# A change to a kernel

A Trainium2 kernel in raw Bass. Each change is traced through the code before it is run; then its result is given, and at the end why.

## The inputs

From the reference program:

~~~python
kernel_name = 'mk_hybrid_d1_jaxref_r8_64d692'
~~~

The reference program's inputs, by name, type and shape:

~~~text
L0_attn_a_x: float32 [16, 256, 128]
L0_attn_a_wq: float32 [128, 128]
L0_attn_a_bq: float32 [128]
L0_attn_a_wk: float32 [128, 128]
L0_attn_a_bk: float32 [128]
L0_attn_a_wv: float32 [128, 128]
L0_attn_a_bv: float32 [128]
L0_attn_a_wo: float32 [128, 128]
L0_attn_a_bo: float32 [128]
L0_attn_b_W_qkv: float32 [128, 384]
L0_attn_b_b_qkv: float32 [384]
L0_attn_b_W_proj: float32 [128, 128]
L0_attn_b_b_proj: float32 [128]
L0_ffn_Wr: float32 [128, 8]
L0_ffn_Wg: float32 [8, 128, 512]
L0_ffn_Wu: float32 [8, 128, 512]
L0_ffn_Wd: float32 [8, 512, 128]
~~~

## The kernel

This version passes the check below. Parts that the changes do not touch are left out, as marked.

~~~python
from contextlib import ExitStack
import concourse.bass as bass
from concourse import mybir
F32 = mybir.dt.float32
BF16 = mybir.dt.bfloat16
I32 = mybir.dt.int32
ALU = mybir.AluOpType
ACT = mybir.ActivationFunctionType
AX_X = mybir.AxisListType.X
P = 128
B, T, D = 16, 256, 128
H, HD = 16, 8
NBLK = B * T // P
TERMS = 6
ROWS = TERMS * HD
E, HID = 8, 512
HB = HID // P
G = 2
GBLK = NBLK // G
NT = 2 * GBLK + E - 1
CST_DESC, CST_TILE, CST_HEAD, CST_TRIU = 0, E, E + NT, E + NT + P
CST_COLS = CST_TRIU + P
TILES = G * NT
# ... lines 24 to 28 left out
RING = 3
RSQRT_MAGIC = float(0x5F3759DF)
def after(eng, sem, value):
    if isinstance(value, int) and value <= 0:
        return
    eng.wait_ge(sem, value)
class Layer:
    pass
def build(nc, A, out):
    with ExitStack() as ctx:
# ... lines 39 to 48 left out
        psO = [psum("psO0"), psum("psO1")]
        psM = psum("psM")
# ... lines 51 to 61 left out
        xT = [sb(f"xT{r}", [P, T]) for r in range(RING)]
# ... lines 63 to 88 left out
        wr = sb("wr", [P, E])
        xn = sb("xn", [P, NBLK, D])
        gb = [pT[:].rearrange("p a (b c) -> p (a b) c", c=D), xn[:]]
# ... lines 92 to 94 left out
        xnT = [sb(f"xnT{i}", [P, 4 * P]) for i in range(4)]
        lg = sb("lg", [P, GBLK, E])
# ... lines 97 to 100 left out
        counts = sb("counts", [P, 2 * P])
# ... lines 102 to 104 left out
        slot = [sb(f"slot{g}", [P, 2, GBLK], I32) for g in range(G)]
# ... lines 106 to 117 left out
        xg = [dram(f"xg{g}", (NT * P, D)) for g in range(G)]
        eo = [dram(f"eo{g}", (NT * P, D)) for g in range(G)]
# ... lines 120 to 129 left out
        s_ln = [sem("s_ln0"), sem("s_ln1"), sem("s_ln2"), sem("s_ln3")]
# ... lines 131 to 138 left out
        r_sem = {n: sem("R_" + n) for n in ["xn", "T_ps", "T", "lg_ps", "lg", "d12", "e12", "pickb", "cnt_ps", "cnt",
                                            "slots", "x"]}
        r_scat = [sem(f"R_scat{g}") for g in range(G)]
        r_gat = [[sem(f"R_gat{g}{q}") for q in range(4)] for g in range(G)]
        f_sem = {n: sem("F_" + n) for n in ["T_ps", "xT", "gu", "silu", "h", "hT_ps", "hTa", "hTb", "y_ps", "y"]}
        f_ld = [sem(f"F_ld{i}") for i in range(2)]
        f_st = [sem(f"F_st{i}") for i in range(2)]
# ... lines 146 to 166 left out
        LA = layer("A", True)
        LB = layer("B", False)
# ... lines 169 to 171 left out
        def pe_setup(pe, L):
# ... lines 173 to 175 left out
            for o in range(2):
                last = nc.tensor.matmul(psM[:, o:o + 1], L.b_perm[0:1, o, :], ones_row[0:1, 0:1],
                                        start=(o == 0), stop=True, skip_group_check=True)
            last.then_inc(s["bcol_ps"], 1)
        def pe_step(pe, L, j, c, P_, V_, S_, T_, O_):
# ... lines 181 to 184 left out
            def pv_quad(b, r, q):
# ... lines 186 to 188 left out
                for kb in range(2):
                    for i in range(4):
# ... lines 191 to 198 left out
                        last = nc.tensor.matmul(psO[q // 2][32 * i:32 * i + 32, o0 + dst[0]:o0 + dst[1]],
                                                vp[r][:, kb, h, :], pT[:, h % 8, src[0]:src[1]],
                                                start=(kb == 0), stop=(kb == 1), skip_group_check=True)
                last.then_inc(s["PV"], 1)
            def out_transposes(qb):
                for q in range(4):
                    last = nc.tensor.transpose(psN[:, q * P:(q + 1) * P], oT[:, q, qb * P:(qb + 1) * P], ident[:])
                last.then_inc(s["tO_ps"], 1)
# ... lines 207 to 212 left out
            def max_transposes(b, u):
                for qb in range(2):
                    src = mxu if L.causal else mx3
                    last = nc.tensor.transpose((psM, psN)[u][0:8, qb * P:(qb + 1) * P], src[:, u, qb, :], ident[:])
                last.then_inc(s["mT"], 1)
            for h in range(H):
# ... lines 219 to 221 left out
                def scores(half):
                    ps, q_, k_ = psS[par], qst[rS], kst[rS]
                    q0 = slice(half * P, half * P + P)
                    n = P if L.causal and half == 0 else T
                    c0 = (P if L.causal else T) * half
                    return nc.tensor.matmul(ps[:, c0:c0 + n], q_[r64, t, q0], k_[r64, t, 0:n],
                                            start=(half == 0), stop=True, skip_group_check=True)
                def scores_t(half):
                    ps, q_, k_ = psT[1 - par], qst[rT], kst[rT]
                    q0 = P if L.causal and half == 1 else 0
                    c0 = T * half
# ... lines 233 to 264 left out
                if h == 1 and S_ and not L.causal:
# ... lines 266 to 271 left out
                    for u in range(2):
                        last = nc.tensor.matmul(psM[0:8, 2 * H + u:2 * H + u + 1],
                                                prow[0:1, 2, 8 * u:8 * u + 8], ones_row[0:1, 0:1],
                                                start=False, stop=True, skip_group_check=True)
                    last.then_inc(s["bc_ps"], 1)
                if h == (2 if L.causal else 3) and P_:
# ... lines 278 to 285 left out
                    for k in range(2):
                        last = nc.tensor.transpose(psM[:, k * P:(k + 1) * P], xs[:, k, :], ident[:])
                    last.then_inc(s["xT_ps"], 1)
                if h == 5 and P_:
                    after(pe, s["xT"], j + 1)
                    for o in range(2):
                        last = nc.tensor.matmul(psM[:, o * T:(o + 1) * T], L.w_perm[:, o, :], xT[rP][:],
                                                start=(o == 0), stop=True, skip_group_check=True)
                    last.then_inc(s["qk_ps"], 1)
                if h == 12 and V_:
# ... lines 296 to 300 left out
                    else:
                        after(pe, s["qk"], 2 * B)
                    after(pe, s["v"], bS)
                    for k in range(2):
                        last = nc.tensor.matmul(psM[:, k * P:(k + 1) * P], xT[rS][:, k * P:(k + 1) * P],
                                                L.w_in[:, 2, :], start=(k == 0), stop=True, skip_group_check=True)
                    last.then_inc(s["v_ps"], 1)
                if h == 14 and P_ and not L.causal:
                    after(pe, s["col"], 4 * j + 2)
                    after(pe, s["v"], bS + 1)
                    after(pe, s["bc"], 2 * (j - 1))
                    nc.tensor.matmul(psM[:, 0:T], head_ones, absq[:],
                                     start=True, stop=True, skip_group_check=True).then_inc(s["qsum_ps"], 1)
                if h == 15 and P_ and not L.causal:
                    after(pe, s["col"], 4 * j + 4)
                    after(pe, s["qsum"], j + 1)
                    for i in range(4):
                        last = nc.tensor.transpose(psM[0:1, i * P:(i + 1) * P], st[:, i:i + 1], ident[:])
                    last.then_inc(s["row_ps"], 1)
                if h == 4 and O_:
                    after(pe, s["oT"], 2 * bO + 2)
                    if T_:
                        after(pe, s["m2"], 2 * (bT + 1))
# ... lines 324 to 330 left out
                if h == 9 and S_:
                    after(pe, s["mxu"] if L.causal else s["mx"], 2 * bS + 1 if L.causal else 16 * bS + 8)
                    after(pe, s["qk"], 2 * (j + 1) if P_ else 2 * B)
                    after(pe, s["v"], bS)
                    if not L.causal:
                        after(pe, s["bc"], 2 * (j - 1))
# ... lines 337 to 346 left out
        def act_setup(act, L):
            act.wait_ge(L.s["bcol_ps"], 1)
            nc.scalar.activation(L.b_col[:], psM[:, 0:2], ACT.Copy).then_inc(L.s["bcol"], 1)
            act.wait_ge(L.s["bcol"], 1)
        def act_step(act, L, j, c, P_, V_, S_, T_, O_):
# ... lines 352 to 361 left out
            def high_max(b, u, ring):
                after(act, s["mT"], 2 * b + u + 1)
                after(act, s["mscr"], 16 * (2 * b + u))
                if L.causal:
                    nc.scalar.activation(mrow[0:8, 0, :], (psM, psN)[u][0:8, 0:T], ACT.Copy).then_inc(s["m1"], 1)
                else:
                    after(act, s["bc"], 2 * (b + 1))
                    nc.scalar.activation(mrow[0:8, 0, :], (psM, psN)[u][0:8, 0:T], ACT.Identity,
                                         bias=neg_shift[ring][0:8, u:u + 1]).then_inc(s["m1"], 1)
            def evac_oT(b, half):
                after(act, s["PV"], 4 * b + 2 * half + 2)
                after(act, s["tO_ps"], 2 * b)
                nc.scalar.activation(oT[:, 2 * half:2 * half + 2, :], psO[half][:].rearrange("p (a t) -> p a t", a=2),
# ... lines 375 to 379 left out
            for h in range(H):
# ... lines 381 to 384 left out
                if h == (3 if L.causal else 4) and P_:
                    after(act, s["xT_ps"], j + 1)
                    after(act, s["v_ps"], j - 2)
                    nc.scalar.activation(xT[rP][:], psM[:, 0:T], ACT.Copy).then_inc(s["xT"], 1)
                if h in (6, 7) and P_:
                    after(act, s["qk_ps"], j + 1)
                    after(act, s["split"], 4 * j)
                    if not L.causal:
                        after(act, s["col"], 4 * j)
                    for o in (h - 6,):
                        nc.scalar.activation(qk[:, o, :], psM[:, o * T:(o + 1) * T], ACT.Identity,
# ... lines 396 to 404 left out
                if T_:
# ... lines 406 to 408 left out
                    if L.causal:
                        nc.scalar.activation(pT[:, g % 8, 0:cols], psT[g % 2][:, 0:cols], ACT.Exp,
                                             scale=float(HD) ** -0.5).then_inc(s["exp"], 1)
                    else:
                        i = POS[g]
                        r = (c - 3) % 3
                        nc.scalar.activation(pT[:, g % 8, 0:cols], psT[g % 2][:, 0:cols], ACT.Exp,
                                             scale=scb[r][:, 0, i:i + 1],
                                             bias=scb[r][:, 1, i:i + 1]).then_inc(s["exp"], 1)
                if h in (9, 12) and P_ and L.causal:
                    split_copy(h // 12)
                if h == 8 and P_ and not L.causal:
# ... lines 421 to 423 left out
                if h in (4, 10, 11) and P_ and not L.causal:
# ... lines 425 to 427 left out
                    src = (qk[:, 0, :], qk[:, 1, :], xT[rP][:])[i - 1]
                    if i == 3:
                        after(act, s["xT"], j + 1)
# ... lines 431 to 442 left out
        def dve_step(dve, L, j, c, P_, V_, S_, T_, O_):
# ... lines 444 to 446 left out
            C_ = not L.causal and 0 <= j - 1 < B
# ... lines 448 to 453 left out
            def low_max(b, u, ring):
                after(dve, s["m1"], 2 * b + u + 1)
                shift = 0.0 if L.causal else neg_shift[ring][0:8, u:u + 1]
                nc.vector.scalar_tensor_tensor(out=mrow[0:8, 1, :], in0=(psM, psN)[u][0:8, 0:T], scalar=shift,
                                               in1=mrow[0:8, 0, :], op0=ALU.add,
                                               op1=ALU.subtract).then_inc(s["m2"], 1)
            def normalise(qb):
# ... lines 461 to 465 left out
                nc.vector.tensor_tensor(out=on[:].rearrange("p (h c) -> p h c", c=HD), in0=o4[:, :, 0:HD],
                                        in1=rden[:].unsqueeze(2).to_broadcast([P, H, HD]),
                                        op=ALU.mult).then_inc(s["on"], 1)
            def residual(qb):
                after(dve, s["y"], 2 * bO + qb + 1)
                after(dve, s["xb"], bO + 1)
                blk = x[:, bass.ds(2 * bO + qb, 1), :]
                nc.vector.tensor_tensor(out=blk, in0=blk, in1=psN[:, P:2 * P].unsqueeze(1),
                                        op=ALU.add).then_inc(s["x1"], 1)
            for h in range(H):
                if L.causal and ((h == 8 and S_) or (h == 0 and T_)):
# ... lines 477 to 481 left out
                if S_:
# ... lines 483 to 485 left out
                    if h % 8 == 0:
                        if L.causal:
# ... lines 488 to 490 left out
                    n = 3 if L.causal else 2
# ... lines 492 to 494 left out
                if h == 0 and P_:
                    after(dve, s["xT_ps"], j)
                    for k in range(2):
                        blk = 2 * j + k
                        ins = nc.vector.tensor_scalar(xs[:, k, :].unsqueeze(1), x[:, bass.ds(blk, 1), :],
                                                      mean_rstd[:, bass.ds(blk, 1), 0:1].rearrange("p a b -> p (a b)"),
                                                      mean_rstd[:, bass.ds(blk, 1), 1:2].rearrange("p a b -> p (a b)"),
# ... lines 502 to 516 left out
                if h == 1 and S_ and not L.causal:
                    r = (c - 2) % 3
                    after(dve, s["bc_ps"], j - 1)
                    after(dve, s["exp"], 16 * (j - 5) + 16)
                    nc.vector.tensor_copy(scb[r][:].rearrange("p a h -> p (a h)"),
                                          psM[:, 0:2 * H]).then_inc(s["bc"], 1)
                    nc.vector.tensor_copy(neg_shift[r][:], psM[0:8, 2 * H:2 * H + 2]).then_inc(s["bc"], 1)
                if h == 14 and P_ and not L.causal:
                    after(dve, s["qsum_ps"], j + 1)
                    after(dve, s["row_ps"], j)
                    nc.vector.tensor_reduce(st[:, 0:1], psM[:, 0:T], AX_X, ALU.max).then_inc(s["qsum"], 1)
                if h == 15 and P_ and not L.causal:
                    after(dve, s["row_ps"], j + 1)
                    after(dve, s["pool"], PCH * j)
                    for i, op in enumerate((ALU.max, ALU.add, ALU.max)):
                        for u in range(2):
                            src = psM[0:1, i * P:(i + 1) * P].rearrange("p (a u t i) -> p u a t i", a=2, u=2, i=HD)
# ... lines 534 to 537 left out
                    nc.vector.tensor_reduce(row[0:1, 48:49], psM[0:1, 3 * P:4 * P], AX_X,
                                            ALU.max).then_inc(s["row"], 1)
                if h == 11 and P_ and L.causal:
# ... lines 541 to 543 left out
                if h == 13 and V_:
                    after(dve, s["v_ps"], bS + 1)
                    after(dve, s["PV"], 4 * (bS - 2))
                    for k in range(2):
                        ins = nc.vector.tensor_tensor(
                            out=vp[rS][:, k, :, 0:HD], in0=psM[:, k * P:(k + 1) * P].rearrange("p (h c) -> p h c", c=HD),
# ... lines 550 to 553 left out
                if h == 14 and P_ and L.causal:
# ... lines 555 to 559 left out
        def pool_step(pool, L, j, c, P_, V_, S_, T_, O_):
            s = L.s
            bT = j - 3
            if L.pool_hook:
                L.pool_hook(pool, j, 0)
# ... lines 565 to 571 left out
            if not L.causal and 0 <= j - 1 < B:
                S2, C, NC, KK, V, W, SH, Y = (prow[0:1, i, :] for i in range(8))
                q_row, fro, k_col = (row[0:1, 16 * i:16 * i + 16] for i in range(3))
                inf_x = row[0:1, 48:49].to_broadcast([1, H])
# ... lines 576 to 585 left out
                after(pool, s["bc_ps"], j - 1)
                for n, (o, a, b_, op) in enumerate(ops):
                    if n > 0:
                        after(pool, s["pool"], PCH * (j - 1) + n)
# ... lines 590 to 595 stand in the diff
                after(pool, s["scr_w"], 96 * j)
                for n, (o, a, b_, op) in enumerate(((part[:, :, 0, :], qk[:], nothing, ALU.add),
                                                    (rest[:], qk[:], part[:, :, 0, :], ALU.subtract),
                                                    (part[:, :, 1, :], rest[:], nothing, ALU.add),
# ... lines 600 to 603 left out
            if not L.causal:
                L.pool_hook(pool, j, H)
            if L.causal and T_:
                for h in range(H):
                    after(pool, s["exp"], 16 * bT + h + 1)
# ... lines 609 to 611 left out
                    if L.pool_hook:
                        L.pool_hook(pool, j, h + 1)
        def sp_step(sp, L, j, c, P_, V_, S_, T_, O_):
            s = L.s
            bS, bT = j - 2, j - 3
            def max_rows(b, u, r):
                after(sp, s["m2"], 2 * b + u + 1)
# ... lines 619 to 627 left out
            stack = 0 <= j - 1 < B
            b, r = j - 1, (c - 1) % 3
            if stack:
# ... lines 631 to 637 left out
                sp.dma_start(scr_part[1, :, 0:3:2, :], k3[:, 0:1, :].to_broadcast([P, 2, T])).then_inc(s["scr_w"], 16)
# ... lines 639 to 657 left out
        def pipeline(step, eng, L):
            def flags(j):
                return [0 <= j < B] + [0 <= j - d < B for d in (2, 2, 3, 4)]
            for j in range(B + 4):
                step(eng, L, j, j % 3, *flags(j))
        def dve_ln_stats(dve, lo, hi, done):
            for k in range(lo, hi):
                ins = nc.vector.bn_stats(bn6[:, k, :], x[:, k, :])
            link(ins)
            for k in range(lo, hi):
                ins = nc.vector.bn_aggr(mean_rstd[:, k, :], bn6[:, k, :])
            link(ins)
            dve_ln_root(lo, hi, done)
        def dve_ln_root(lo, hi, done):
            ve, y, a = (nwt[:, i, lo:hi] for i in range(3))
            link(nc.vector.tensor_scalar(ve, mean_rstd[:, lo:hi, 1], EPS, None, ALU.add))
            rsqrt(ve, y, a)
            nc.vector.tensor_copy(mean_rstd[:, lo:hi, 1], y).then_inc(done, 1)
# ... lines 676 to 682 left out
        def tiles_done(p, count):
            return 16 * ((count + 1 - p) // 2)
        def ffn_over(eng, l):
            eng.wait_ge(f_sem["y"], TILES * (l + 1))
            for i in range(2):
                eng.wait_ge(f_st[i], tiles_done(i, TILES * (l + 1)))
        def layer_over(eng, L):
            s = L.s
            for name, count in (("x1", 2 * B), ("y", 2 * B), ("exp", 16 * B), ("PV", 4 * B), ("oT", 2 * B),
# ... lines 692 to 699 stand in the diff
                    ins = nc.vector.bn_stats(bn6[:, k, :], x[:, k, :])
                if h == 7:
                    link(ins)
            elif h < 10:
                for k in range(lo + 8 * (h - 8), lo + 8 * (h - 7)):
                    ins = nc.vector.bn_aggr(mean_rstd[:, k, :], bn6[:, k, :])
                link(ins)
            elif h == 10:
                dve_ln_root(lo, lo + GBLK, done)
                dve.wait_ge(done, times)
        def dve_tokens(dve, n, lo, hi):
            for k in range(lo, hi):
                nc.vector.tensor_scalar(xn[:, k, :], x[:, k, :], mean_rstd[:, k, 0:1], mean_rstd[:, k, 1:2],
                                        ALU.subtract, ALU.mult).then_inc(r_sem["xn"], 1)
        def pe_tokens(pe, n, i):
            g, r = n % G, r_sem
            pe.wait_ge(r["xn"], GBLK * n + 4 * i + 4)
            if i > 0:
                pe.wait_ge(r["T"], 4 * n + i)
            for m in range(4):
                last = nc.tensor.transpose(psM[:, m * P:(m + 1) * P],
                                           xn[:, g * GBLK + 4 * i + m, :], ident[:])
            last.then_inc(r["T_ps"], 1)
        def pe_logits(pe, n, i):
            g, r = n % G, r_sem
# ... lines 725 to 745 stand in the diff
            after(act, r["lg_ps"], 4 * (n - 1) + i + 1)
            nc.scalar.activation(xnT[i][:], psM[:], ACT.Copy).then_inc(r["T"], 1)
        def act_weights(act, n):
# ... lines 749 to 768 stand in the diff
            w = wgt[g]
            shape = [P, GBLK, E]
# ... lines 771 to 780 stand in the diff
                link(nc.vector.tensor_tensor(out=ea[:], in0=lg[:], in1=wide(v12[:, i, :]), op=ALU.is_equal))
                link(nc.vector.tensor_tensor(out=ea[:], in0=ea[:], in1=desc, op=ALU.mult))
                link(nc.vector.tensor_reduce(slotf[:, 0, :], ea[:], AX_X, ALU.max))
                link(nc.vector.tensor_tensor(out=pick[i][:], in0=desc, in1=wide(slotf[:, 0, :]), op=ALU.is_equal))
            if stage == 0:
                link(nc.vector.scalar_tensor_tensor(out=lg[:], in0=pick[0][:], scalar=-1e38, in1=lg[:],
                                                    op0=ALU.mult, op1=ALU.add))
            if stage == 1:
# ... lines 789 to 792 left out
            if stage == 2:
# ... lines 794 to 798 left out
            cnt = counts[:, P:2 * P].rearrange("p (k e) -> p k e", e=E)
            pre = counts[:, 0:P].rearrange("p (k e) -> p k e", e=E)
            a, b = ea, eb
            end = pc[:, 1, :]
            if stage == 3:
                link(nc.vector.tensor_copy(ea[:], cnt))
# ... lines 805 to 808 left out
            if stage == 4:
# ... lines 810 to 813 left out
            if stage == 5:
                link(nc.vector.tensor_copy(pc[:, 0, :], pci[:, 0, :]))
                c, d = 0, 1
                for sh in (1, 2, 4):
                    nc.vector.tensor_copy(pc[:, d, 0:sh], pc[:, c, 0:sh])
                    link(nc.vector.tensor_tensor(out=pc[:, d, sh:], in0=pc[:, c, sh:], in1=pc[:, c, :E - sh], op=ALU.add))
                    c, d = d, (2 if d == 1 else 1)
                link(nc.vector.tensor_tensor(out=pc[:, 3, :], in0=end, in1=pc[:, 0, :], op=ALU.subtract))
            if stage == 6:
                link(nc.vector.tensor_tensor(out=b[:], in0=a[:], in1=cnt, op=ALU.subtract))
# ... lines 824 to 829 left out
            if stage == 7:
                tile0 = cst[0:1, CST_TILE:CST_TILE + NT]
                link(nc.vector.tensor_tensor(out=cmpt[:], in0=end[0:1].unsqueeze(1).to_broadcast([1, NT, E]),
                                             in1=tile0.unsqueeze(2).to_broadcast([1, NT, E]), op=ALU.is_le))
                link(nc.vector.tensor_reduce(tef[:], cmpt[:], AX_X, ALU.add))
# ... lines 835 to 862 stand in the diff
            nc.vector.scalar_tensor_tensor(out=blk, in0=gb[0][:, bass.ds(2 * k + i, 1), :], scalar=w,
                                           in1=blk, op0=ALU.mult, op1=ALU.add).then_inc(r_sem["x"], 1)
        def dve_combine_0(dve, l, k):
            n = 2 * l + 1
            dve_add_expert(n, k, 0)
            dve.wait_ge(r_sem["x"], 2 * GBLK * (n - 1) + 2 * k + 1)
            dve_add_expert(n, k, 1)
        def dve_combine_1(dve, n, q):
            dve.wait_ge(r_gat[1][q], 16 * 8 * (n // G + 1))
            for i in range(2):
                for k in range(4 * q, 4 * q + 4):
                    blk = x[:, GBLK + k, :]
# ... lines 875 to 892 stand in the diff
            f, n0 = f_sem, l * TILES
# ... lines 894 to 899 stand in the diff
            if live(k, 0):
                e = pe.value_load(te[0:1, k:k + 1], min_val=0, max_val=(E - 1) * HID)
                after(pe, f["xT"], n0 + k + 1)
                after(pe, f["silu"], n0 + k - 1)
                after(pe, f["h"], n0 + k - 1)
                nc.tensor.matmul(psS[p][:], xTt[p][:], wg[:, bass.ds(e, HID)], start=True, stop=True)
                nc.tensor.matmul(psT[p][:], xTt[p][:], wu[:, bass.ds(e, HID)],
                                 start=True, stop=True).then_inc(f["gu"], 1)
            if live(k, 1):
# ... lines 909 to 914 stand in the diff
                        hb = 2 * half_ + m
                        last = nc.tensor.transpose(psO[half_][:, m * P:(m + 1) * P],
                                                   hh[1 - p][:, hb * P:(hb + 1) * P], ident[:])
                    last.then_inc(f["hT_ps"], 1)
            if live(k, -2):
                e = pe.value_load(te[0:1, k - 2:k - 1], min_val=0, max_val=(E - 1) * HID)
                after(pe, f["hTa"], n0 + k - 1)
                after(pe, f["hTb"], n0 + k - 1)
                after(pe, f["y"], n0 + k - 2)
                for hb in range(HB):
                    last = nc.tensor.matmul(psN[:, 0:P], hT[p][:, hb, :], wd[:, bass.ds(e + hb * P, P)],
                                            start=(hb == 0), stop=(hb == HB - 1))
                last.then_inc(f["y_ps"], 1)
        def act_tile(act, l, k, p):
            f, n0 = f_sem, l * TILES
            def tokens(t, p):
                after(act, f["T_ps"], n0 + t + 1)
                after(act, f["gu"], n0 + t - 1)
                nc.scalar.activation(xTt[p][:], psM[:, 0:P], ACT.Copy).then_inc(f["xT"], 1)
# ... lines 934 to 937 left out
            if live(k, 0):
                after(act, f["gu"], n0 + k + 1)
                after(act, f["h"], n0 + k - 1)
                nc.scalar.activation(sg[p][:], psS[p][:], ACT.Silu).then_inc(f["silu"], 1)
            if live(k, -1):
                after(act, f["hT_ps"], 2 * (n0 + k) - 1)
                after(act, f["y_ps"], n0 + k - 2)
                nc.scalar.activation(hT[1 - p][:, 0:2, :], psO[0][:, 0:2 * P].rearrange("p (a c) -> p a c", a=2),
                                     ACT.Copy).then_inc(f["hTa"], 1)
        def dve_tile(dve, l, k, p):
            f, n0 = f_sem, l * TILES
            if live(k, -1):
                after(dve, f["hT_ps"], 2 * (n0 + k))
                after(dve, f["y_ps"], n0 + k - 2)
                nc.vector.tensor_copy(hT[1 - p][:, 2:4, :],
                                      psO[1][:, 0:2 * P].rearrange("p (a c) -> p a c", a=2)).then_inc(f["hTb"], 1)
            if live(k, 0):
                after(dve, f["silu"], n0 + k + 1)
                after(dve, f["hT_ps"], 2 * (n0 + k - 1))
                nc.vector.tensor_tensor(out=hh[p][:], in0=sg[p][:], in1=psT[p][:], op=ALU.mult).then_inc(f["h"], 1)
            if live(k, -2):
                after(dve, f["y_ps"], n0 + k - 1)
                after(dve, f_st[p], 8 * (n0 + k - 2 - p))
                nc.vector.tensor_copy(ysb[p][:], psN[:, 0:P]).then_inc(f["y"], 1)
        def sp_tile(sp, l, k, p, g_load, g_store):
            f, n0 = f_sem, l * TILES
            if k == 0:
                for t in range(2):
                    after(sp, f["T_ps"], n0)
                    sp.dma_start(xin[t][:], xg[0][t * P:(t + 1) * P, :]).then_inc(f_ld[t], 16)
            if live(k, 2):
                row0 = (k + 2 - g_load * NT) * P
                after(sp, f["T_ps"], n0 + k + 1)
                sp.dma_start(xin[p][:], xg[g_load][row0:row0 + P, :]).then_inc(f_ld[p], 16)
            if live(k, -2):
                row0 = (k - 2 - g_store * NT) * P
                after(sp, f["y"], n0 + k - 1)
                sp.dma_start(eo[g_store][row0:row0 + P, :], ysb[p][:]).then_inc(f_st[p], 16)
# ... lines 976 to 983 left out
        def sp_ffn(sp, l):
            def dispatched(g):
                sp.wait_ge(r_scat[g], 16 * 2 * GBLK * (l + 1))
            dispatched(0)
            if l > 0:
                for g in range(G):
                    for q in range(4):
                        sp.wait_ge(r_gat[g][q], 16 * 8 * l)
            for k in range(TILES + 2):
                if k == NT - 2:
# ... lines 994 to 1009 stand in the diff
            if j in (3, 4):
                w, name = ((wg, "L0_ffn_Wg"), (wu, "L0_ffn_Wu"))[j - 3]
                sp.dma_start(w[:].rearrange("p (e h) -> p e h", e=E)[:, experts, :],
                             A[name].rearrange("e c h -> c e h")[:, experts, :]).then_inc(s_wffn, 16)
# ... lines 1014 to 1017 left out
            if j == 6:
                done = LB.s["w"] if point < 2 else LB.s["w_vo"]
                lo, hi = point * D, (point + 1) * D
                w = A["L0_attn_b_W_proj"] if point == 3 else A["L0_attn_b_W_qkv"][:, lo:hi]
                b = A["L0_attn_b_b_proj"] if point == 3 else A["L0_attn_b_b_qkv"][lo:hi]
                sp.dma_start(LB.w_in[:, point, :], w).then_inc(done, 16)
                row_ = b.rearrange("(a n) -> a n", a=1)
                sp.dma_start(LB.b_in[0:1, point, :] if point < 2 else LB.b_wide[:, point - 2, :],
# ... lines 1026 to 1056 stand in the diff
                    if h == 0:
                        pe.wait_ge(L.s["v"], B)
                    pe_tokens(pe, n + 1, h // 2)
                if j == 19 and h in (3, 6, 9):
                    if h == 3:
                        pe.wait_ge(L.s["oT"], 2 * B - 1)
                    pe_logits(pe, n + 1, h // 3 - 1)
                if l == 0 and j == 19 and h == 10:
                    pe.wait_ge(r_sem["slots"], 2)
                    pe_setup(pe, LB)
# ... lines 1067 to 1075 stand in the diff
                if l == 0 and j == 19 and h == 14:
                    act_setup(act, LB)
            return hook
        def dve_beside(l):
            n = 2 * l
            def hook(dve, j, h):
                if l == 0 and j == 1 and h == 15:
                    dve.wait_ge(s_xrest, 16)
                    dve_ln_stats(dve, 4, GBLK, s_lnA)
# ... lines 1085 to 1090 left out
                    nc.vector.memset(half[0:1, 1, :], 1.5).then_inc(s_half, 1)
                    dve.wait_ge(s_cst, 16)
                    nc.vector.memset(onesb[:], 1.0).then_inc(s_half, 1)
                    nc.vector.tensor_copy(triu[:], cst[:, CST_TRIU:CST_TRIU + P]).then_inc(s_half, 1)
                if l == 1 and (j, h) in ((3, 7), (4, 7), (5, 7), (6, 0)):
# ... lines 1096 to 1116 stand in the diff
                        dve.wait_ge((LA, LB)[l].s["x1"], NBLK - 4)
                        dve_ln_stats(dve, GBLK, NBLK - 4, s_ln[n + 1])
                        dve.wait_ge(s_ln[n + 1], 1)
                    else:
                        dve_tokens(dve, n + 1, GBLK, NBLK - 4)
                if l == 0 and j == 18 and h == 15:
                    dve_setup(dve, LB)
            return hook
# ... lines 1125 to 1130 stand in the diff
            if i < 3:
                for h in ((0, 1, 2, 3, 4), (5, 6, 7, 8), (9, 10))[i]:
                    dve_ln_at(dve, h, 0, s_lnB, 1)
        @block.sync
        def _(sp):
            sp.dma_start(x[:, 0:4, :], x_dram[:, 0:4, :]).then_inc(s_xin, 16)
            load_layer(sp, LA, [A["L0_attn_a_w" + c] for c in "qkvo"], [A["L0_attn_a_b" + c] for c in "qkvo"])
            sp.dma_start(x[:, 4:, :], x_dram[:, 4:, :]).then_inc(s_xrest, 16)
            sp.dma_start(cst[:], A["const"]).then_inc(s_cst, 16)
            pipeline(sp_step, sp, LA)
            sp_ffn(sp, 0)
            pipeline(sp_step, sp, LB)
            sp_ffn(sp, 1)
            sp.wait_ge(r_sem["x"], 2 * GBLK * 3)
            sp.dma_start(out_dram[:, 0:GBLK, :], x[:, 0:GBLK, :]).then_inc(s_out, 16)
            for q in range(4):
                lo = GBLK + 4 * q
                sp.wait_ge(r_sem["x"], 2 * GBLK * 3 + 8 * (q + 1))
                sp.dma_start(out_dram[:, lo:lo + 4, :], x[:, lo:lo + 4, :]).then_inc(s_out, 16)
            sp.wait_ge(s_out, 16 * 5)
        @block.gpsimd
        def _(pool):
# ... lines 1153 to 1162 left out
                ins = nc.gpsimd.memset(kst[r][:], -1.0)
            for r in range(RING):
                nc.gpsimd.memset(vp[r][:], 0.0).then_inc(s_mset, 1)
            pool.wait_ge(s_mset, RING)
# ... lines 1167 to 1189 stand in the diff
                    pipeline(act_step, act, LB)
        @block.vector
        def _(dve):
            nc.vector.memset(ones_row[:], 1.0).then_inc(s_const_dve, 1)
            dve.wait_ge(s_xin, 16)
            dve_ln_stats(dve, 0, 4, s_lnA)
            dve.wait_ge(s_lnA, 1)
            dve.wait_ge(s_const, 4)
            nc.vector.tensor_copy(identb[:], ident[:]).then_inc(s_const_dve, 1)
            dve_setup(dve, LA)
# ... lines 1200 to 1215 stand in the diff
                dve_combine_1(dve, 3, q)
        @block.tensor
        def _(pe):
            pe.wait_ge(s_const, 4)
            pe_setup(pe, LA)
            pipeline(pe_step, pe, LA)
            for l in range(2):
# ... lines 1223 to 1230 stand in the diff
def constants():
    import numpy as np
    c = np.zeros((P, CST_COLS), np.float32)
    c[:, CST_DESC:CST_DESC + E] = E - np.arange(E)
    c[:, CST_TILE:CST_TILE + NT] = P * np.arange(NT)
# ... lines 1236 to 1261 left out
~~~

## The check

Each version is built for the chip and then run in the instruction-level simulator with its race detector on. The run must end, and the outputs must be finite and agree with the reference within bounds. A version can fail by a data race, a semaphore race, a deadlock, NaN or inf, wrong values, a read of memory that it has not written, or a refusal by the build. The simulator fills memory that was never written with NaN and refuses most reads of bytes that still belong to an earlier tile.

## Change 1, to the kernel above

~~~diff
--- before.py
+++ after.py
@@ -590,6 +590,8 @@
                     if n == 6:
                         after(pool, s["seed"], 2 * j)
                     nc.gpsimd.tensor_tensor(out=o, in0=a, in1=b_, op=op).then_inc(s["pool"], 1)
+            if not L.causal:
+                L.pool_hook(pool, j, 1)
             if not L.causal and P_:
                 nothing = zero[:, 0:1].unsqueeze(2).to_broadcast([P, 2, T])
                 after(pool, s["qk"], 2 * (j + 1))
@@ -692,8 +694,9 @@
                                 ("onT", 2 * B), ("stack", 64 * B), ("mrow", 64 * B), ("v", B), ("split", 4 * B),
                                 ("pT", 16 * B)):
                 eng.wait_ge(s[name], count)
-        logit_bank = [psM, psO[0]]
-        count_bank = [psM, psO[1]]
+        def logit_bank(g, i):
+            return psO[0] if g == 1 and i < 3 else psM
+        ROUTE_LN, ROUTE_XN, ROUTE_T, ROUTE_LG, ROUTE_PICK, ROUTE_CNT, ROUTE_SLOT = 1, 2, 3, 4, 5, 7, 8
         def dve_ln_at(dve, h, lo, done, times):
             if h < 8:
                 for k in (lo + 2 * h, lo + 2 * h + 1):
@@ -725,21 +728,27 @@
             pe.wait_ge(r["T"], 4 * n + (4 if g == 0 else i + 1))
             for m in range(4):
                 k = 4 * i + m
-                last = nc.tensor.matmul(logit_bank[g][:, E * k:E * k + E], xnT[i][:, m * P:(m + 1) * P], wr[:],
+                last = nc.tensor.matmul(logit_bank(g, i)[:, E * k:E * k + E], xnT[i][:, m * P:(m + 1) * P], wr[:],
                                         start=True, stop=True, skip_group_check=True)
             last.then_inc(r["lg_ps"], 1)
         def pe_counts(pe, n):
-            g, r = n % G, r_sem
+            r = r_sem
             pe.wait_ge(r["pickb"], n + 1)
             rhs = pickb[:].rearrange("p k e -> p (k e)")
-            ps = count_bank[g]
+            ps = psM
             nc.tensor.matmul(ps[:, 0:P], triu[:], rhs, start=True, stop=True, skip_group_check=True)
             nc.tensor.matmul(ps[:, P:2 * P], onesb[:], rhs, start=True, stop=True,
                              skip_group_check=True).then_inc(r["cnt_ps"], 1)
-        def pe_route(pe, n):
-            pe_tokens(pe, n, 3)
-            pe_logits(pe, n, 3)
-            pe_counts(pe, n)
+        def pe_route(pe, l, k):
+            n, free = 2 * l + 1, l * TILES + k + 1
+            if k in (ROUTE_T, ROUTE_LG, ROUTE_CNT):
+                pe.wait_ge(f_sem["xT"], free)
+            if k == ROUTE_T:
+                pe_tokens(pe, n, 3)
+            if k == ROUTE_LG:
+                pe_logits(pe, n, 3)
+            if k == ROUTE_CNT:
+                pe_counts(pe, n)
         def act_tokens(act, n, i):
             r = r_sem
             act.wait_ge(r["T_ps"], 4 * n + i + 1)
@@ -749,20 +758,41 @@
             r = r_sem
             act.wait_ge(r["d12"], n + 1)
             nc.scalar.activation(e1[:], v12[:, 2, :], ACT.Exp).then_inc(r["e12"], 1)
-        def act_route(act, n):
-            act_tokens(act, n, 3)
-            act_weights(act, n)
+        def act_route(act, l, k):
+            if k == ROUTE_T:
+                act_tokens(act, 2 * l + 1, 3)
+            if k == ROUTE_CNT:
+                act_weights(act, 2 * l + 1)
         def dve_counts(dve, n):
             r = r_sem
             dve.wait_ge(r["cnt_ps"], n + 1)
-            nc.vector.tensor_copy(counts[:], count_bank[n % G][:, 0:2 * P]).then_inc(r["cnt"], 1)
+            nc.vector.tensor_copy(counts[:], psM[:, 0:2 * P]).then_inc(r["cnt"], 1)
             dve.wait_ge(r["cnt"], n + 1)
-        def dve_route(dve, n):
-            for stage in (0, 1, 2):
-                dve_route_part(dve, n, stage)
-            dve_counts(dve, n)
-            for stage in range(3, 8):
-                dve_route_part(dve, n, stage)
+        def dve_logits(dve, n, lo, hi, count):
+            r = r_sem
+            dve.wait_ge(r["lg_ps"], 4 * n + hi)
+            c0, c1 = 4 * E * lo, 4 * E * hi
+            nc.vector.tensor_copy(lg[:].rearrange("p k e -> p (k e)")[:, c0:c1],
+                                  logit_bank(n % G, hi - 1)[:, c0:c1]).then_inc(r["lg"], 1)
+            dve.wait_ge(r["lg"], count)
+        def dve_route(dve, l, k):
+            n = 2 * l + 1
+            if k == ROUTE_LN:
+                dve_ln_stats(dve, NBLK - 4, NBLK, s_ln[n])
+                dve.wait_ge(s_ln[n], 2)
+            if k == ROUTE_XN:
+                dve_tokens(dve, n, NBLK - 4, NBLK)
+            if k == ROUTE_LG:
+                dve_logits(dve, n, 3, 4, 3 * l + 3)
+            if k == ROUTE_PICK:
+                dve_route_part(dve, n, 0)
+                dve_route_part(dve, n, 1)
+            if k == ROUTE_CNT:
+                dve_counts(dve, n)
+            if k == ROUTE_SLOT:
+                dve_route_part(dve, n, 2)
+            if ROUTE_SLOT < k <= ROUTE_SLOT + 5:
+                dve_route_part(dve, n, k - ROUTE_SLOT + 2)
         def dve_route_part(dve, n, stage):
             g = n % G
             r = r_sem
@@ -771,10 +801,6 @@
             desc = cst[:, CST_DESC:CST_DESC + E].unsqueeze(1).to_broadcast(shape)
             def wide(a):
                 return a.unsqueeze(2).to_broadcast(shape)
-            if stage == 0:
-                dve.wait_ge(r["lg_ps"], 4 * (n + 1))
-                nc.vector.tensor_copy(lg[:].rearrange("p k e -> p (k e)"), logit_bank[g][:, 0:P]).then_inc(r["lg"], 1)
-                dve.wait_ge(r["lg"], n + 1)
             if stage < 2:
                 i = stage
                 link(nc.vector.tensor_reduce(v12[:, i, :], lg[:], AX_X, ALU.max))
@@ -835,28 +861,32 @@
                 link(nc.vector.tensor_scalar(tef[:], tef[:], float(E - 1), float(HID), ALU.min, ALU.mult))
                 nc.vector.tensor_copy(te[:, g * NT:(g + 1) * NT], tef[:]).then_inc(r["slots"], 1)
                 nc.vector.tensor_copy(slot[g][:], slotf[:]).then_inc(r["slots"], 1)
-        def pool_scatter(pool, n, pairs):
-            g = n % G
-            if pairs[0] == 0:
+        def pool_scatter(pool, n, pair):
+            g, k, i = n % G, pair // 2, pair % 2
+            if pair == 0:
                 pool.wait_ge(r_sem["slots"], 2 * (n + 1))
-            for pair in pairs:
-                k, i = pair // 2, pair % 2
-                nc.gpsimd.indirect_dma_start(
-                    xg[g], bass.IndirectOffsetOnAxis(ap=slot[g][:, i, k:k + 1], axis=0),
-                    xn[:, g * GBLK + k, :], None).then_inc(r_scat[g], 16)
-        def pool_gather(pool, n, quarters):
-            g = n % G
-            if quarters[0] == 0:
-                for i in range(2):
-                    pool.wait_ge(f_st[i], tiles_done(i, NT * (n + 1)))
+            nc.gpsimd.indirect_dma_start(
+                xg[g], bass.IndirectOffsetOnAxis(ap=slot[g][:, i, k:k + 1], axis=0),
+                xn[:, g * GBLK + k, :], None).then_inc(r_scat[g], 16)
+        def pool_gather(pool, n, pair):
+            g, k, i = n % G, pair // 2, pair % 2
+            if pair == 0:
+                for p in range(2):
+                    pool.wait_ge(f_st[p], tiles_done(p, NT * (n + 1)))
                 if g == 1:
                     pool.wait_ge(r_scat[0], 16 * 2 * GBLK * (n // G + 1))
                     pool.wait_ge(r_scat[1], 16 * 2 * GBLK * (n // G + 1))
-            for k in range(4 * quarters[0], 4 * quarters[-1] + 4):
-                for i in range(2):
-                    nc.gpsimd.indirect_dma_start(
-                        gb[g][:, 2 * k + i, :], None, eo[g],
-                        bass.IndirectOffsetOnAxis(ap=slot[g][:, i, k:k + 1], axis=0)).then_inc(r_gat[g][k // 4], 16)
+            nc.gpsimd.indirect_dma_start(
+                gb[g][:, pair, :], None, eo[g],
+                bass.IndirectOffsetOnAxis(ap=slot[g][:, i, k:k + 1], axis=0)).then_inc(r_gat[g][k // 4], 16)
+        def pool_ffn(pool, l):
+            n0 = l * TILES
+            for pair in range(2 * GBLK):
+                pool.wait_ge(f_sem["y"], n0 + ROUTE_SLOT + 4 + 3 * pair // 4)
+                pool_scatter(pool, 2 * l + 1, pair)
+            for pair in range(2 * GBLK):
+                pool.wait_ge(f_sem["y"], n0 + NT + pair + 1)
+                pool_gather(pool, 2 * l, pair)
         def dve_add_expert(n, k, i):
             blk = x[:, bass.ds(k, 1), :]
             w = wgt[0][:, i, bass.ds(k, 1)]
@@ -875,18 +905,13 @@
                     nc.vector.scalar_tensor_tensor(out=blk, in0=gb[1][:, 2 * k + i, :], scalar=wgt[1][:, i, k:k + 1],
                                                    in1=blk, op0=ALU.mult, op1=ALU.add).then_inc(r_sem["x"], 1)
                 dve.wait_ge(r_sem["x"], 2 * GBLK * n + 8 * q + 4 * (i + 1))
-        def tile_loop(step, eng, l, second=None, window=None, between=None, last=None):
-            start = TILES - 2 - GBLK
+        def tile_loop(step, eng, l, before=None, behind=None):
             for k in range(TILES + 2):
-                if k == NT - 3 and second is not None:
-                    second()
-                if k == start and window is not None:
-                    window()
+                if before is not None:
+                    before(eng, l, k)
                 step(eng, l, k, k % 2)
-                if start <= k < TILES - 2 and between is not None:
-                    between(eng, l, k - start)
-                if k >= TILES - 2 and last is not None:
-                    last(eng, l, k - TILES + 2)
+                if behind is not None:
+                    behind(eng, l, k)
         def live(k, d):
             return 0 <= k + d < TILES
         def pe_tile(pe, l, k, p):
@@ -894,6 +919,12 @@
             def tokens(t, p):
                 after(pe, f_ld[p], 8 * (n0 + t - p) + 16)
                 after(pe, f["xT"], n0 + t)
+                if t == ROUTE_T + 1:
+                    after(pe, r_sem["T"], 4 * (2 * l + 2))
+                if t == ROUTE_LG + 1:
+                    after(pe, r_sem["lg"], 3 * l + 3)
+                if t == ROUTE_CNT + 1:
+                    after(pe, r_sem["cnt"], 2 * l + 2)
                 nc.tensor.transpose(psM[:, 0:P], xin[p][:], ident[:]).then_inc(f["T_ps"], 1)
             if k == 0:
                 tokens(0, 0)
@@ -909,6 +940,7 @@
                 tokens(k + 1, 1 - p)
             if live(k, -1):
                 after(pe, f["h"], n0 + k)
+                after(pe, r_sem["lg"], 3 * l + 2)
                 for half_, done in ((0, "hTa"), (1, "hTb")):
                     after(pe, f[done], n0 + k - 1)
                     for m in range(2):
@@ -994,16 +1026,22 @@
                     dispatched(1)
                 sp_tile(sp, l, k, k % 2, int(k + 2 >= NT), int(k - 2 >= NT))
         def pool_beside(l):
+            s = (LA, LB)[l].s
             def hook(pool, j, h):
-                if l == 1 and j in (0, 2, 3, 4) and h == H:
-                    q = max(j - 1, 0)
-                    pool_gather(pool, 1, range(q, q + 1))
-                if j == 18 and l == 0:
-                    if h == 0:
+                if l == 1 and j < 5:
+                    lo, hi = {0: (0, 2), 1: (2, 4), H: (4, 7)}[h]
+                    for pair in range(7 * j + lo, min(7 * j + hi, 2 * GBLK)):
+                        pool_gather(pool, 1, pair)
+                if l == 0 and j in (17, 18):
+                    pair = 17 * (j - 17) + h
+                    if pair == 0:
                         pool.wait_ge(s_zfill, 16 * 8)
-                    pool_scatter(pool, 0, range(h, h + 1))
-                if j == 18 and l == 1 and h == 0:
-                    pool_scatter(pool, 2, range(17))
+                    if pair < 2 * GBLK:
+                        pool_scatter(pool, 0, pair)
+                if l == 1 and j in (17, 18) and h == 0:
+                    for i in range(H):
+                        pool.wait_ge(s["exp"], 16 * (j - 3) + i + 1)
+                        pool_scatter(pool, 2, 16 * (j - 17) + i)
             return hook
         def sp_beside(sp, j, point):
             experts = slice(2 * point, 2 * point + 2)
@@ -1026,31 +1064,31 @@
                              row_ if point < 2 else row_.to_broadcast([P, D])).then_inc(done, 16)
                 if point == 0:
                     sp.dma_start(wr[:], A["L0_ffn_Wr"]).then_inc(s_wffn, 16)
-            if j in (16, 17):
+            if j in (15, 16):
                 sp.wait_ge(s_zero, 1)
                 t0, t1 = (NT * point // 4, NT * (point + 1) // 4)
-                sp.dma_start(xg[j - 16].rearrange("(t p) d -> p t d", p=P)[:, t0:t1, :],
+                sp.dma_start(xg[j - 15].rearrange("(t p) d -> p t d", p=P)[:, t0:t1, :],
                              zero[:].unsqueeze(1).to_broadcast([P, t1 - t0, D])).then_inc(s_zfill, 16)
         def pe_beside(l):
             L, n = (LA, LB)[l], 2 * l
             def hook(pe, j, h):
                 if j == 1 and h == 15:
                     pe.wait_ge(L.s["w_vo"], 64)
-                if j == 17 and 2 <= h < 6:
+                if j == 16 and 2 <= h < 6:
                     if h == 2:
                         pe.wait_ge(s_wffn, 16 * 17)
                         pe.wait_ge(s_half, 4)
-                        pe.wait_ge(L.s["v"], B - 1)
+                        pe.wait_ge(L.s["v"], B - 2)
                         if l == 1:
-                            pe.wait_ge(L.s["bc"], 2 * B)
+                            pe.wait_ge(L.s["bc"], 2 * (B - 1))
                     pe_tokens(pe, n, h - 2)
-                if j == 17 and h == 7:
+                if j == 16 and h == 7:
                     for i in range(4):
                         pe_logits(pe, n, i)
-                if j == 17 and h == 8:
-                    pe.wait_ge(r_sem["lg"], n + 1)
-                if j == 17 and h == 11:
-                    pe.wait_ge(L.s["m2"], 2 * B - 1)
+                if j == 16 and h == 8:
+                    pe.wait_ge(r_sem["lg"], 3 * l + 1)
+                if j == 16 and h == 11:
+                    pe.wait_ge(L.s["m2"], 2 * (B - 1) - 1)
                     pe_counts(pe, n)
                     pe.wait_ge(r_sem["cnt"], n + 1)
                 if j == 19 and h in (0, 2, 4):
@@ -1067,9 +1105,9 @@
             return hook
         def act_beside(l):
             def hook(act, j, h):
-                if j == 17 and 3 <= h < 7:
+                if j == 16 and 3 <= h < 7:
                     act_tokens(act, 2 * l, h - 3)
-                if j == 17 and h == 11:
+                if j == 16 and h == 11:
                     act_weights(act, 2 * l)
                 if j == 19 and h in (1, 3, 5):
                     act_tokens(act, 2 * l + 1, h // 2)
@@ -1096,21 +1134,23 @@
                     dve_combine_1(dve, 1, j - 3)
                 if l == 1 and j == 6:
                     dve_ln_at(dve, h, GBLK, s_lnB, 2)
-                if j == 16:
+                if j == 14:
                     if h == 0:
                         dve.wait_ge((LA, LB)[l].s["x1"], GBLK)
                     dve_ln_at(dve, h, 0, s_ln[n], 1)
-                    if 11 <= h < 15:
-                        dve_tokens(dve, n, 4 * (h - 11), 4 * (h - 10))
-                if j == 17 and h in (8, 9):
+                if j == 15 and h % 4 == 1:
+                    dve_tokens(dve, n, h - 1, h + 3)
+                if j == 16 and h in (8, 9):
+                    if h == 8:
+                        dve_logits(dve, n, 0, 4, 3 * l + 1)
                     dve_route_part(dve, n, h - 8)
-                if j == 17 and h == 11:
+                if j == 16 and h == 11:
                     dve_counts(dve, n)
-                if j == 17 and h == 12:
+                if j == 16 and h == 12:
                     dve_route_part(dve, n, 2)
-                if j == 17 and 13 <= h < 16:
+                if j == 16 and 13 <= h < 16:
                     dve_route_part(dve, n, h - 10)
-                if j == 18 and h < 2:
+                if j == 17 and h < 2:
                     dve_route_part(dve, n, h + 6)
                 if j == 18 and h in (6, 8):
                     if h == 6:
@@ -1125,6 +1165,24 @@
         LA.sp_hook = sp_beside
         for l, L in enumerate((LA, LB)):
             L.pe_hook, L.act_hook, L.dve_hook, L.pool_hook = pe_beside(l), act_beside(l), dve_beside(l), pool_beside(l)
+        def pe_before(pe, l, k):
+            pe_route(pe, l, k)
+            if k == NT - 3:
+                pe.wait_ge(r_sem["slots"], 4 * l + 4)
+        def dve_behind(dve, l, k):
+            q, at = divmod(k - NT - 11, 8)
+            if 0 <= q < 3 and at % 2 == 0:
+                blocks = [4 * q + at // 2]
+            elif q == 3 and at < 2:
+                blocks = [12 + 2 * at, 13 + 2 * at]
+            else:
+                blocks = []
+            for b in blocks:
+                if b % 4 == 0:
+                    dve.wait_ge(r_gat[0][b // 4], 16 * 8 * (l + 1))
+                dve_combine_0(dve, l, b)
+            if l == 0 and k >= TILES - 2:
+                dve_ln_tail(dve, l, k - TILES + 2)
         def dve_ln_tail(dve, l, i):
             if i == 0:
                 dve.wait_ge(r_sem["x"], 2 * GBLK * (2 * l + 1))
@@ -1167,23 +1225,19 @@
             for r in range(RING):
                 nc.gpsimd.memset(vp[r][:, :, :, HD:HD + 1], 1.0).then_inc(s_mset, 1)
             pipeline(pool_step, pool, LA)
-            pool_scatter(pool, 0, range(17, 2 * GBLK))
-            pool_scatter(pool, 1, range(2 * GBLK))
-            pool_gather(pool, 0, range(4))
+            pool_ffn(pool, 0)
             pool.wait_ge(s_half, 2)
             pipeline(pool_step, pool, LB)
-            pool_scatter(pool, 2, range(17, 2 * GBLK))
-            pool_scatter(pool, 3, range(2 * GBLK))
-            pool_gather(pool, 2, range(4))
-            pool_gather(pool, 3, range(4))
+            pool_ffn(pool, 1)
+            for pair in range(2 * GBLK):
+                pool_gather(pool, 3, pair)
         @block.scalar
         def _(act):
             act_setup(act, LA)
             pipeline(act_step, act, LA)
             for l in range(2):
                 layer_over(act, (LA, LB)[l])
-                act_route(act, 2 * l + 1)
-                tile_loop(act_tile, act, l)
+                tile_loop(act_tile, act, l, before=act_route)
                 if l == 0:
                     ffn_over(act, 0)
                     act.wait_ge(r_sem["x"], 2 * GBLK)
@@ -1200,16 +1254,8 @@
             pipeline(dve_step, dve, LA)
             for l in range(2):
                 layer_over(dve, (LA, LB)[l])
-                n = 2 * l + 1
-                dve_ln_stats(dve, NBLK - 4, NBLK, s_ln[n])
-                dve.wait_ge(s_ln[n], 2)
-                dve_tokens(dve, n, NBLK - 4, NBLK)
-                dve_route(dve, n)
-                def gathered():
-                    for q in range(4):
-                        dve.wait_ge(r_gat[0][q], 16 * 8 * (l + 1))
-                tile_loop(dve_tile, dve, l, window=gathered, between=dve_combine_0,
-                          last=dve_ln_tail if l == 0 else None)
+                dve_logits(dve, 2 * l + 1, 0, 3, 3 * l + 2)
+                tile_loop(dve_tile, dve, l, before=dve_route, behind=dve_behind)
                 if l == 0:
                     pipeline(dve_step, dve, LB)
             for q in range(4):
@@ -1223,8 +1269,7 @@
                 layer_over(pe, (LA, LB)[l])
                 pe.wait_ge(r_sem["slots"], 4 * l + 2)
                 pe.wait_ge(LB.s["bcol"], 1)
-                pe_route(pe, 2 * l + 1)
-                tile_loop(pe_tile, pe, l, second=lambda: pe.wait_ge(r_sem["slots"], 4 * l + 4))
+                tile_loop(pe_tile, pe, l, before=pe_before)
                 if l == 0:
                     ffn_over(pe, 0)
                     pipeline(pe_step, pe, LB)
~~~

### Trace

1. Hunks in order.
 - `pool_step`: extra hook call `(j, 1)` for the non-causal layer.
 - `logit_bank` becomes a function (psO[0] for g=1, i<3, else psM); counts always use psM.
 - `pe_route`, `act_route` and `dve_route` are cut into pieces keyed on FFN tile k (1, 2, 3, 4, 5, 7, 8 to 13).
 - New `dve_logits`; `R_lg` now rises three times per layer.
 - Scatter and gather work pair by pair; `pool_ffn` paces them on `F_y`.
 - `tile_loop` takes `before` and `behind`.
 - `tokens` in `pe_tile` gains waits on `R_T`, `R_lg` and `R_cnt`; the psO transposes gain one on `R_lg`.
 - The even route moves one step earlier (j=16), its LN to j=14, xn to j=15, zero fill to 15 and 16, scatters to 17 and 18.
 - `dve_behind` spreads the combine.

2. Constants: GBLK=16, NT=2*16+8-1=39, TILES=78, 32 pairs per group. The FFN loop has k=0..79.

3. Pool hook, layer B. Does each pair occur once? At j<5 the arguments h are 0, 1 and 16, all keys of the dict. j=0 issues 0..6, j=1 issues 7..13, j=4 issues 28, 29 | 30, 31 | `range(32, 32)`. That is 32 pairs, eight per `r_gat[1][q]`. `dve_combine_1(1, q)` waits 128 from j=3 on, so the counts agree. Layer A calls h=0 and, through `h + 1`, 1..16: at j=17 pairs 0..16, at j=18 pairs 17..33 with `pair < 2 * GBLK` cutting at 31. T_ holds for both (bT=14, 15).

4. `R_lg` values. Even route gives 3l+1, the copy after `layer_over` 3l+2, the one at k=4 3l+3. For l=1 these are 4, 5, 6; the waits use the same expressions. `lg_ps` is waited at 4n+hi: 4n+3 for i=0..2 and 4n+4 for i=3, as `pe_logits` increments once per i.

5. psM in the FFN: can a token transpose meet the route there? `tokens(k+1)` is issued in step k. At k=3, PE waits `F_xT` >= n0+4, so tile 3 has been evacuated; then `pe_tokens(n,3)` fills all 512 columns. ACT evacuates and raises `R_T` to 4n+4. `tokens(4)` has t == ROUTE_T+1 and waits 4*(2l+2)=4(n+1). Ordered both ways.

6. At k=4, PE waits `F_xT` >= n0+5, and the logits land in columns 96..127. DVE copies `c0,c1 = 96,128`. `tokens(5)` waits 3l+3. At k=7, `F_xT` >= n0+8 precedes the counts, and `tokens(8)` waits cnt 2l+2 = n+1. ACT's own tile reads of psM wait `F_T_ps`, which PE gives only afterwards. The Trainium skill says two engines in one bank and quadrant collide even on disjoint columns; these waits separate every pair of users.

7. psO[0]: DVE reads columns 0..95 before its tile loop. PE's first transpose there is in step 1, behind `after(pe, r_sem["lg"], 3 * l + 2)`. Closed. `start=True` on each logit matmul clears only written bits, and no group there accumulates across matmuls.

8. Does the interleaving hang? DVE gives LN at k=1 and xn at k=2, before PE's k=3 needs 16(n+1) of xn. At k=7 DVE blocks in `dve_counts` until PE arrives. PE's step 6 needs h of tile 5 (DVE step 5), hTb of tile 4 (step 5) and y of tiles 0..3 (by step 5); ahead of the counts `pe_route` needs xT of tile 7 from ACT step 6. None of them needs DVE step 7. `pickb` must come from stage 0 or 1 (DVE k=5); its line is left out, but both old and new hooks place `pe_counts` before stage 2. ACT's `act_weights` at k=7 waits `d12`; stage 2 at k=8 follows. Stages 3..7 fall at k=9..13.

9. Scatter and second group. Slots for odd n are ready at k=13. Pair 0 waits y n0+12 (tile 11, DVE k=13); pair 31 waits 12+93//4=35, DVE k=36. SP needs `dispatched(1)` at k=37, having loaded through tile 38 already. PE's slots wait at k=36 protects the first te read of group 1 at k=39; te writes for group 1 are disjoint from the entries being loaded. No cycle.

10. Gather and combine. Pair p waits y n0+40+p, at most 71 of 78. `divmod(k-50, 8)`: k=50, 52, 54, 56 give blocks 0..3; 58..64 give 4..7; 66..72 give 8..11; k=74 gives 12, 13 and k=75 gives 14, 15. Negative q gives nothing. Quarter waits are at blocks 0, 4, 8, 12; quarter 3 needs y 71 (DVE k=72), before k=74. The tail at k=76..79 follows all combines. The `R_x` wait 2*16*(n-1)+2b+1 still meets blocks taken in order.

11. Buffers under the gathers: `gb[0]` is pT. Pool reaches a gather only after y of this FFN, and DVE passed `layer_over` with "PV" and "pT" first. `gb[1]` is xn; the pair-0 wait on both `r_scat` totals closes scatter reads before overwriting. Layer B rewrites xn at j=15, after `combine_1` at j<=6.

12. Even route one step earlier. x1 >= 16 at j=14: residuals through bO=9 have given 20. mean_rstd 0..15 is overwritten while xs at j=14, 15 uses blocks 28..31. Tokens at h=1, 5, 9, 13 cover 0..15. psM guards at j=16: v after j=15 is 14=B-2; bc after h=1 is 2*15=2(B-1); m2 for b=14, u=0 is 29=2(B-1)-1. P_ is false, so no projection uses psM; V at h=12 follows the cnt wait.

13. Can pool wait on itself at j=17? Layer A pool waits slots 2, which DVE gives at j=17, h=1. PV needs pool's masks only for heads that come later; parts of `pe_step` are left out, and the printed lines show no earlier need. Layer B waits exp up to 16*15 at j=17, and pool has no other non-causal work there (C and P_ are past). Zero fill at SP j=15, 16 makes eight DMAs, waited as 16*8 before pair 0.

14. Slot and te reuse: slot[0] is rewritten at layer B j=17, after its gathers were waited by DVE; slot[1] at l=1 k=13, after `combine_1`. Aliases of route scratch, if any, stand in lines left out.

15. Forecast: no printed line fails. The riskiest new access is the route's use of psM between token tiles. The `F_xT` wait ahead of it and the `R_T`, `R_lg` and `R_cnt` waits in `tokens` close it. The version is expected to pass; residual doubt lies in left-out step ordering and aliases.

Verdict before the run: it passes the check (chance of passing: 80 in 100).

### Result

The version passed the check. It also gave the right result on a Trainium2 chip.

## Why change 1 passed

A near version deadlocked:

~~~text
DeadlockException: Deadlock detected!
simulate(): machine quiescent with 7 timeline(s) still parked — deadlock:
  Core 0: DVE waits for PE, PE waits for DVE.
  Core 0: DVE is stuck at I-9943 (EventSemaphore, just before kernel.py:982): F_hT_ps (Sem145) is 6 and must be >= 8. PE I-16861 (Matmult, kernel.py:946) would add 1, but comes 3 instructions after I-16856, where PE is stuck; 305 more instructions would add to it.
  Core 0: PE is stuck at I-16856 (Matmult, kernel.py:926): R_lg (Sem122) is 2 and must be >= 3. DVE I-9952 (TensorCopy, kernel.py:775) would add 1, but comes 6 instructions after I-9943, where DVE is stuck; 3 more instructions would add to it.
[cut]
~~~

From that version to this one:

~~~diff
--- before.py
+++ after.py
@@ -783,10 +783,12 @@
             if k == ROUTE_XN:
                 dve_tokens(dve, n, NBLK - 4, NBLK)
+            if k == ROUTE_LG:
+                dve_logits(dve, n, 3, 4, 3 * l + 3)
             if k == ROUTE_PICK:
-                dve_logits(dve, n, 3, 4, 3 * l + 3)
                 dve_route_part(dve, n, 0)
                 dve_route_part(dve, n, 1)
+            if k == ROUTE_CNT:
+                dve_counts(dve, n)
             if k == ROUTE_SLOT:
-                dve_counts(dve, n)
                 dve_route_part(dve, n, 2)
             if ROUTE_SLOT < k <= ROUTE_SLOT + 5:
~~~

The easiest place to break is the mutual wait at the new token guards. In step k=4, PE runs `tokens(5)`, which waits `after(pe, r_sem["lg"], 3 * l + 3)`, before it issues that step's `hT_ps` transposes. DVE's `dve_tile` at k=4 starts with `after(dve, f["hT_ps"], 2 * (n0 + k))`, which is 8 for l=0. DVE must therefore raise `R_lg` to 3 before its own step 4. `if k == ROUTE_LG: dve_logits(dve, n, 3, 4, 3 * l + 3)` runs through `before` at k=4 and does so.

The near version put that call under `ROUTE_PICK`, k=5, behind `dve_tile` of k=4. Its message shows the cycle: DVE at `F_hT_ps` 6 of 8, PE at `R_lg` 2 of 3, and the copy that would add 1 six instructions behind DVE's wait. Six is two increments from each of PE steps 1 to 3.

`dve_counts` moved from k=8 to k=7 for the same shape: `tokens(8)` in PE step 7 waits `R_cnt`, while DVE step 7 needs `F_hT_ps` 14. That second cycle was not run. The rule comes from the code's per-engine order, confirmed by the message.

The trace in hindsight. The forecast was right. Step 8 decided the hang question for the counts at k=7, but not for the logits copy at k=4. Step 6 named the wait in `tokens(5)` and the copy without setting them against DVE's `F_hT_ps` wait of 8 in step 4, the pair on which the near version stopped.

Step 13 is right that layer B waits "exp up to 16*15" at j=17: for i=15 the wait is 16*14+16 = 240. At j=18, which the step does not count, it rises to 16*15+16 = 256, the total of 16*B that `layer_over` also waits for, so the conclusion stands.

Steps 8, 13 and 14 leaned partly on left-out lines (`pickb`, `d12`, parts of `pe_step`, scratch aliases). The pass settles step ordering and aliases for the simulator, and the correct chip run supports it there.

To carry over. When work is slotted into software-pipelined loops on several engines, place each consumer's release before any wait in its own loop step that the blocked producer satisfies only later in that step. Check this for every added guard with the actual step numbers.
